# A change to a kernel

A Trainium2 kernel in raw Bass. Each change is traced through the code before it is run; then its result is given, and at the end why.

## The inputs

From the reference program:

~~~python
kernel_name = 'mk_gnn_resnorm_d4_gnn_r64_1dfcb5'
~~~

The reference program's inputs, by name, type and shape:

~~~text
x: float32 [100000, 64]
src: int32 [50000]
dst: int32 [50000]
edge_type_200: int32 [50000]
edge_weight: float32 [50000]
L0_gnn_relation_embed: float32 [200, 64]
L0_gnn_W_h: float32 [64, 256]
L0_gnn_W_t: float32 [64, 256]
L0_gnn_W_r: float32 [64, 256]
L0_gnn_att_h: float32 [4, 64]
L0_gnn_att_t: float32 [4, 64]
L0_gnn_att_r: float32 [4, 64]
L0_gnn_W_o: float32 [256, 64]
L1_gnn_W: float32 [64, 64]
L1_gnn_b: float32 [64]
L1_gnn_gamma: float32 [64]
L1_gnn_beta: float32 [64]
L2_gnn_W: float32 [3, 64, 64]
L2_gnn_bias: float32 [64]
L3_gnn_W_lin: float32 [64, 64]
L3_gnn_b_lin: float32 [64]
L3_gnn_eps: float32 [1]
L3_gnn_W1: float32 [64, 64]
L3_gnn_gamma: float32 [64]
L3_gnn_beta: float32 [64]
L3_gnn_W2: float32 [64, 64]
~~~

## The kernel

This version passes the check below. Parts that the changes do not touch are left out, as marked.

~~~python
from contextlib import ExitStack, contextmanager
import concourse.bass as bass
from concourse import mybir
P = 128
N = 100000
E = 50000
D = 64
H = 4
R = 200
BLK = 256
NBLK = 392
NP = BLK * NBLK
J = NP // P
TILES = 392
EP = TILES * P
# ... lines 16 to 75 left out
def recycle(nc):
    nc.clear_and_free_semaphores(SPENT)
    SPENT.clear()
    nc.all_engine_barrier()
# ... lines 80 to 83 left out
    def sb(name, shape, dt=F32):
        return ctx.enter_context(nc.sbuf_tensor(name, shape, dt))
# ... lines 86 to 99 left out
    t.turned = sb("turned", [Q, 3, 4, BLK])
# ... lines 101 to 126 left out
def histogram(nc, t, lo, hi):
    with ExitStack() as ctx:
        def sb(name, shape, dt=F32):
            return ctx.enter_context(nc.sbuf_tensor(name, shape, dt))
# ... lines 131 to 185 left out
        def _(pe_):
# ... lines 187 to 210 left out
            for k, source in enumerate((node[:, 0], cnt[:, 1], node[:, 1])):
                for g in range(4):
                    pe_.wait_ge(chain, 26 if k == 0 else 26 + 4 * (k - 1) + g + 1)
                    for m in range(2):
                        ins = nc.tensor.transpose(ps[0:Q, 4 + g, m * P:(m + 1) * P],
                                                  source[:, m, g * Q:(g + 1) * Q], t.ident[:])
# ... lines 217 to 231 left out
def make_keys(nc, t, key, w, lo, hi, y, flip, arrays):
    with ExitStack() as ctx:
        def sb(name, shape, dt=F32):
            return ctx.enter_context(nc.sbuf_tensor(f"mk_{name}", shape, dt))
# ... lines 236 to 249 left out
        def _(sp):
            for n, a in enumerate(arrays[0:3]):
# ... lines 252 to 284 left out
def order_keys(nc, t, key, w, y, z, flip, raw):
    with ExitStack() as ctx:
        def sb(name, shape, dt=F32):
            return ctx.enter_context(nc.sbuf_tensor(f"ok_{name}", shape, dt))
# ... lines 289 to 295 left out
        chain, turned, back = sem("chain"), sem("turned"), sem("back")
# ... lines 297 to 313 left out
        def _(dve):
# ... lines 315 to 317 left out
            def exchange(split, d, source=None):
                a, b = split(side(c.n) if source is None else source[:], d)
                if source is not None:
# ... lines 321 to 369 left out
        def _(sp):
# ... lines 371 to 376 left out
            for o in range(2):
                rows = t.ordered[o, 0:EP].rearrange("(p j) -> p j", p=P)
                after = t.ordered[o, TILES:TILES + EP].rearrange("(p j) -> p j", p=P)
                sp.dma_start(raw[:, o, 1:TILES + 1], rows).then_inc(loaded, 16)
                sp.dma_start(raw[:, o, TILES + 1:TILES + 2], after[:, 0:1], allow_slow_non_contiguous=True).then_inc(loaded, 16)
                sp.dma_start(raw[1:P, o, 0:1], rows[0:P - 1, TILES - 1:TILES], allow_slow_non_contiguous=True).then_inc(loaded, 16)
            sp.wait_ge(loaded, 96)
def read_keys(nc, t, raw):
    with ExitStack() as ctx:
# ... lines 386 to 388 left out
        chain = ctx.enter_context(semaphore(nc, "rk_chain"))
# ... lines 390 to 414 left out
        def sb(name, shape, dt=F32):
            return ctx2.enter_context(nc.sbuf_tensor(name, shape, dt))
# ... lines 417 to 429 left out
    def sb(name, shape, dt=F32):
        return ctx.enter_context(nc.sbuf_tensor(name, shape, dt))
# ... lines 432 to 464 left out
def segment_scan(nc, t, name, factor, adds, outs, reverse, biggest=False):
    C = len(adds)
# ... lines 467 to 471 left out
    with ExitStack() as ctx:
        ends = ctx.enter_context(nc.sbuf_tensor(f"{name}_ends", [P, 2, C], F32))
        across = ctx.enter_context(nc.sbuf_tensor(f"{name}_across", [C, 4, P], F32))
        into = ctx.enter_context(nc.sbuf_tensor(f"{name}_into", [P, C], F32))
        whole = ctx.enter_context(nc.sbuf_tensor(f"{name}_whole", [P, 1], F32))
        ps = ctx.enter_context(nc.psum_tensor(f"{name}_ps", [P, 3, 512], F32))
        chain = ctx.enter_context(semaphore(nc, f"{name}_chain"))
        turned = ctx.enter_context(semaphore(nc, f"{name}_turned"))
        block = ctx.enter_context(nc.Block())
        @block.vector
        def _(dve):
# ... lines 483 to 498 left out
            c.link(nc.vector.tensor_copy(into[:], ps[:, 2, 0:C]))
            for k in range(C):
                c.link(nc.vector.tensor_tensor_scan(way(outs[k]), way(factor), way(adds[k]), into[:, k:k + 1],
# ... lines 502 to 509 left out
def to_tiles(nc, t, name, rows, outs):
    F = len(rows)
    with ExitStack() as ctx:
# ... lines 513 to 515 left out
        turned = ctx.enter_context(semaphore(nc, f"{name}_turned"))
# ... lines 517 to 536 left out
def edge_fields(nc, t):
    with ExitStack() as ctx:
        def sb(name, shape, dt=F32):
            return ctx.enter_context(nc.sbuf_tensor(name, shape, dt))
# ... lines 541 to 554 left out
        with ExitStack() as c2:
            ps = c2.enter_context(nc.psum_tensor("field_ps", [P, 3, 512], F32))
            chain = c2.enter_context(semaphore(nc, "field_chain"))
# ... lines 558 to 560 left out
            turned = c2.enter_context(semaphore(nc, "firsts_turned"))
# ... lines 562 to 584 left out
            def _(dve):
# ... lines 586 to 591 left out
                for k, runs in enumerate((t.runs_s, t.runs_t)):
                    nc.vector.tensor_tensor(runs[:, 1:TILES], keys[:, k, 2:TILES + 1], keys[:, k, 1:TILES], ALU.is_equal)
                    c.link(nc.vector.memset(runs[:, 0:1], 0.0))
                for k, (last, put) in enumerate(((t.last_s, t.put_s), (last_t, t.put_t))):
# ... lines 596 to 612 left out
                for k, (span, node) in enumerate(((t.span_s, t.fix_node_s), (t.span_t, t.fix_node_t))):
                    first, after = keys[:, k, 1:2], keys[:, k, TILES + 1:TILES + 2]
# ... lines 615 to 623 left out
                    c.link(nc.vector.tensor_tensor(a, first, after, ALU.is_equal))
# ... lines 625 to 635 left out
    with ExitStack() as ctx:
        tmp = ctx.enter_context(nc.sbuf_tensor("dinv_tmp", [P, 2, TILES], F32))
        chain = ctx.enter_context(semaphore(nc, "dinv_chain"))
        root = ctx.enter_context(semaphore(nc, "dinv_root"))
# ... lines 640 to 664 left out
def weights(nc, ctx, t, w):
    def sb(name, shape, dt=F32):
        return ctx.enter_context(nc.sbuf_tensor(name, shape, dt))
# ... lines 668 to 686 left out
    with ExitStack() as c2:
# ... lines 688 to 705 left out
        def part(table, m):
            return table.rearrange("(p j) w -> p j w", p=P)[:, m * (J // XC):(m + 1) * (J // XC), :]
# ... lines 708 to 716 left out
        for h in (0, 1):
            half = slice(h * D, (h + 1) * D)
            loads.append((wo4[half], w["L0_gnn_W_o"].rearrange("(h k) d -> k h d", h=H)))
            for n, a in enumerate((w["L1_gnn_W"], w["L2_gnn_W"][0], w["L2_gnn_W"][2], w["L3_gnn_W1_T"], w["L3_gnn_W2_T"])):
                loads.append((stack[half, n, :], a))
            for n, a in enumerate((w["L1_gnn_b"], w["L2_gnn_bias"], w["L3_gnn_b_lin"])):
                loads.append((brow[0:1, n, half], a))
            for n, a in enumerate((w["L3_gnn_gamma"], w["L3_gnn_beta"])):
                loads.append((t.gb3[half, n:n + 1], a.rearrange("o d -> d o")))
            for n, a in enumerate((w["L0_gnn_att_h"], w["L0_gnn_att_t"], w["L0_gnn_att_r"])):
# ... lines 727 to 823 left out
def edge_scores(nc, t, x):
    with ExitStack() as ctx:
        def sb(name, shape, dt=F32):
            return ctx.enter_context(nc.sbuf_tensor("sc_" + name, shape, dt))
# ... lines 828 to 843 left out
        gathered, turned, xt_ready = sems("gathered"), sems("turned"), sems("xt_ready")
# ... lines 845 to 886 left out
        def _(act):
            @skewed(act, PAIRS, 1)
            def _(ago):
                for i, u in ago(1):
                    for q in range(4):
# ... lines 892 to 894 left out
                        for b, (lo, hi) in enumerate(parts):
# ... lines 896 to 899 left out
                    for b, (lo, hi) in enumerate(parts):
# ... lines 901 to 903 left out
        def _(dve):
# ... lines 905 to 908 left out
            def _(ago):
                for i, u in ago(0):
# ... lines 911 to 913 left out
                    for b, (lo, hi) in enumerate(parts):
# ... lines 915 to 927 left out
        def _(pe):
            @skewed(pe, PAIRS, 1)
            def _(ago):
# ... lines 931 to 937 left out
                for i, u in ago(1):
                    pe.wait_ge(xt_ready[u], i + 1)
                    def project(q):
# ... lines 941 to 943 left out
                        for b, (lo, hi) in enumerate(parts):
# ... lines 945 to 947 left out
                    def score(q):
# ... lines 949 to 952 left out
                        for b, (lo, hi) in enumerate(parts):
# ... lines 954 to 965 left out
                    for b, (lo, hi) in enumerate(parts):
# ... lines 967 to 970 left out
def edge_softmax(nc, t):
    with ExitStack() as ctx:
        def sb(name, shape, dt=F32):
            return ctx.enter_context(nc.sbuf_tensor("sm_" + name, shape, dt))
# ... lines 975 to 1012 left out
        with ExitStack() as c2:
            chain = c2.enter_context(semaphore(nc, "sm_chain"))
# ... lines 1015 to 1021 left out
def edge_pass(nc, t, name, kind, runs, span, fix, table=None, idx=None, put=None, target=None):
    heads = kind in ("heads", "heads_out")
    W = H * D if heads else D
    G = table.shape[1] if table is not None else 0
    O = target.shape[1]
    turned = kind in ("heads_out", "cheb2")
    C = {"heads_out": 2, "cheb2": 1}.get(kind, 0)
# ... lines 1029 to 1033 left out
    banks = kind == "heads" and table is not None
    with ExitStack() as ctx:
        def sb(n, shape, dt=F32):
            return ctx.enter_context(nc.sbuf_tensor(f"{name}_{n}", shape, dt))
# ... lines 1038 to 1051 left out
        if table is not None:
            got = sb("got", [P, RING, CT, G])
        if heads and table is not None:
# ... lines 1055 to 1092 left out
        def _(pool):
            def gather(n):
# ... lines 1095 to 1103 left out
                for c in range(CT):
                    at = bass.IndirectOffsetOnAxis(idx[:, n * CT + c:n * CT + c + 1], 0)
                    if heads:
                        pool.indirect_dma_start(out=got[:, u, c, :], out_offset=None, in_=table, in_offset=at,
                                                bounds_check=EP - 1, oob_is_err=False).then_inc(gathered[u], 16)
                    else:
                        pool.indirect_dma_start(out=got[:, u, c, :], out_offset=None, in_=table, in_offset=at
# ... lines 1111 to 1118 left out
            if table is None:
                payload_rows(nc, t, t.raw, 1, range(UNDER_HOP), t.got_t)
            if table is not None:
# ... lines 1122 to 1151 left out
        def _(dve):
# ... lines 1153 to 1156 left out
            if heads and table is not None:
# ... lines 1158 to 1161 left out
            def _(ago):
                for i, u in ago(0):
                    at = bass.ds(order(i, u) * CT, CT)
                    if table is not None:
# ... lines 1166 to 1168 left out
                    if heads:
# ... lines 1170 to 1172 left out
                        if table is None:
# ... lines 1174 to 1208 left out
                    if kind == "gin":
                        dve.wait_ge(gt_done, order(i, u) + 1)
                        wait(dve, lin_done, order(i, u) - 1)
                        for b, (lo, hi) in enumerate(parts):
# ... lines 1213 to 1252 left out
        def _(act):
            if kind == "gin":
                act.dma_start(lin[D:D + 1, :], t.b_lin).then_inc(setup, 16)
            if heads and table is not None:
# ... lines 1257 to 1260 left out
            def _(i):
                for u in range(RING):
# ... lines 1263 to 1270 left out
                    if heads and table is not None:
# ... lines 1272 to 1282 left out
                    if turned:
                        act.wait_ge(rt_done, order(i, u) + 1)
                        past(act, product, i, u, 1)
                        for m in range(C):
                            for b, (lo, hi) in enumerate(parts):
# ... lines 1288 to 1332 left out
def attention(nc, t):
    recycle(nc)
    tables = (t.edges_a, t.edges_b)
    edge_pass(nc, t, "hop0", "heads", t.runs_s, t.span_s, t.fix_edge, target=tables[0])
    for k in range(1, 4):
        recycle(nc)
        a, b = tables[(k - 1) % 2], tables[k % 2]
        edge_pass(nc, t, f"hop{k}", "heads", t.runs_s, t.span_s, t.fix_edge, table=a, idx=t.next_col, target=b)
    recycle(nc)
    edge_pass(nc, t, "hop4", "heads_out", t.runs_s, t.span_s, t.fix_node_s, table=tables[1], idx=t.next_col, put=t.put_s, target=t.sum0)
T = 14
# ... lines 1344 to 1346 left out
def chunk(table, i, u, width=D):
    return table[0:NP, :].rearrange("(p j) w -> p j w", p=P)[:, bass.ds((i * 2 + u) * T, T), 0:width]
# ... lines 1349 to 1352 left out
def dense_pass(nc, t, name, kind, src, add, weight, outs, bias=None, x1=None):
    gathered_in = kind in ("round", "join")
    with ExitStack() as ctx:
        def sb(n, shape, dt=F32):
            return ctx.enter_context(nc.sbuf_tensor(f"{name}_{n}", shape, dt))
# ... lines 1358 to 1370 left out
        if bias is not None:
            biases = 2 if kind == "join" else 1
# ... lines 1373 to 1375 left out
        banks = 1 if kind == "join" else 2
# ... lines 1377 to 1379 left out
        turned, gt_ready, product = sems("turned"), sems("gt_ready"), sems("product")
# ... lines 1381 to 1384 left out
        if kind == "join":
# ... lines 1386 to 1400 left out
        deep = {"first": 5, "cheb": 5, "round": 7, "join": 9}[kind]
        @block.sync
        def _(sp):
            @skewed(sp, STEPS, deep)
            def _(ago):
# ... lines 1406 to 1414 left out
                if kind == "join":
# ... lines 1416 to 1440 left out
        def _(pool):
# ... lines 1442 to 1446 left out
            @skewed(pool, STEPS, SHIFT if kind != "join" else JOIN + 1)
            def _(ago):
# ... lines 1449 to 1456 left out
                if gathered_in:
                    for i, u in ago(SHIFT):
                        pool.wait_ge(scaled[u], i + 1)
                        nc.gpsimd.tensor_tensor(v[:, u], v[:, u], per_feature((beta if kind == "join" else t.beta1)[:]),
# ... lines 1461 to 1467 left out
        def _(dve):
            if bias is not None:
                c = Chain(dve, bias_chain)
                if kind == "join":
# ... lines 1472 to 1475 left out
                    blocks += [(grow[:, q], t.rows[0:1, bias, q], t.gamma1[0:1], gmean[0:1, 2 + n:3 + n])
                               for n, (_, q) in enumerate(halves)]
# ... lines 1478 to 1501 left out
            @skewed(dve, STEPS, {"first": SHIFT, "cheb": NORM, "round": SHIFT, "join": JOIN}[kind])
            def _(ago):
# ... lines 1504 to 1508 left out
                if kind == "join":
# ... lines 1510 to 1528 left out
                for i, u in ago(NORM):
# ... lines 1530 to 1536 left out
                    if kind == "join":
# ... lines 1538 to 1568 left out
                if kind == "join":
# ... lines 1570 to 1581 left out
        def _(pe):
            if bias is not None:
                ins = nc.tensor.matmul(ps_t[0:3, 0, 0:P], t.ones[0:1, 0:3], t.rows[0:1, bias, :], start=True, stop=True)
                if kind == "join":
# ... lines 1586 to 1590 left out
            def _(ago):
                for i, u in ago(TURN):
# ... lines 1593 to 1596 left out
                    if kind == "join":
# ... lines 1598 to 1604 left out
                for i, u in ago(PROD):
# ... lines 1606 to 1615 left out
                    if kind == "join":
# ... lines 1617 to 1620 left out
                    if kind == "join":
# ... lines 1622 to 1624 left out
        def _(act):
            @skewed(act, STEPS, JOIN if kind == "join" else NORM)
            def _(ago):
# ... lines 1628 to 1630 left out
                if kind == "join":
# ... lines 1632 to 1634 left out
                for i, u in ago(TURN):
                    act.wait_ge(turned[u], i + 1)
                    wait(act, (g_product if kind == "join" else product)[u], i)
# ... lines 1638 to 1647 left out
                if kind == "join":
# ... lines 1649 to 1652 left out
def node_degrees(nc, t):
    with ExitStack() as c2:
# ... lines 1655 to 1657 left out
        chain = c2.enter_context(semaphore(nc, "deg_chain"))
        root = c2.enter_context(semaphore(nc, "deg_root"))
# ... lines 1660 to 1688 left out
        def sb(n, shape, dt=F32):
            return ctx.enter_context(nc.sbuf_tensor(f"bn_{n}", shape, dt))
# ... lines 1691 to 1700 left out
        loaded, g_ready, turned, gt_ready, product = sems("loaded"), sems("g_ready"), sems("turned"), sems("gt_ready"), sems("product")
# ... lines 1702 to 1779 left out
        def sb(n, shape, dt=F32):
            return ctx.enter_context(nc.sbuf_tensor(f"last_{n}", shape, dt))
# ... lines 1782 to 1873 left out
CHUNKS = TILES // T
OWN = D + 3
def round_tensors(nc, ctx, t):
    def sb(name, shape, dt=F32):
        return ctx.enter_context(nc.sbuf_tensor(name, shape, dt))
# ... lines 1879 to 1884 left out
    shared = sb("payload_or_bias_rows", [P, CHUNKS, P])
# ... lines 1886 to 1899 left out
    t.own1 = dram("own1", [NP, D + 2])
    t.xt1 = dram("xt1", [NP, D + 2])
    t.state = [None] + [dram(f"state{k}", [NP + EP + P, D]) for k in (1, 2, 3)]
# ... lines 1903 to 1905 left out
def round_weights(nc, t, w):
    with ExitStack() as ctx:
        def sb(n, shape, dt=F32):
            return ctx.enter_context(nc.sbuf_tensor("rw_" + n, shape, dt))
# ... lines 1910 to 1913 left out
        rows = sb("rows", [1, 8, D])
        split, rest = sb("split", [3, 3, D], BF16), sb("rest", [3, 3, D])
        ps = ctx.enter_context(nc.psum_tensor("rw_ps", [P, 2, 512], F32))
        blank, padded, loaded, chain, turned, spread, kept, placed = (sem(n) for n in (
            "blank", "padded", "loaded", "chain", "turned", "spread", "kept", "placed"))
        block = ctx.enter_context(nc.Block())
        @block.sync
        def _(sp):
            sp.wait_ge(blank, 1)
            for k in (1, 2, 3):
                sp.dma_start(t.state[k][NP + EP:NP + EP + P, :], t.tail[:, 0:D]).then_inc(padded, 16)
            sp.dma_start(t.x2[NP:NP + P, :], t.tail[:]).then_inc(padded, 16)
            for h in range(2):
                half = slice(h * D, (h + 1) * D)
                sp.dma_start(cols[half, 0:1], w["L1_gnn_gamma"].rearrange("o d -> d o"), allow_slow_non_contiguous=True).then_inc(loaded, 16)
                sp.dma_start(cols[half, 1:2], w["L1_gnn_beta"].rearrange("o d -> d o"), allow_slow_non_contiguous=True).then_inc(loaded, 16)
            sp.wait_ge(chain, 26)
            sp.dma_start(t.bias_scratch.rearrange("(o r) d -> o r d", o=1), rows[:, 0:6, :]).then_inc(kept, 16)
            sp.wait_ge(kept, 16)
            for k in range(3):
                for n in range(T):
                    sp.dma_start(t.bt[2 * n:2 * n + 2, k, n * D:(n + 1) * D], t.bias_scratch[2 * k:2 * k + 2, :]).then_inc(placed, 16)
            sp.wait_ge(placed, 16 * 3 * T)
            sp.wait_ge(padded, 64)
        @block.tensor
        def _(pe):
            pe.wait_ge(loaded, 64)
            nc.tensor.matmul(ps[0:1, 0, 0:D], cols[0:D, 1:2], t.dense1[0:D, 0:D], start=True, stop=True).then_inc(turned, 1)
            pe.wait_ge(chain, 26)
            for k, row in enumerate((1, 6, 7)):
                ins = nc.tensor.matmul(ps[0:3, 1, k * D:(k + 1) * D], t.ones[0:1, 0:3], rows[:, row, :], start=True, stop=True)
            ins.then_inc(spread, 1)
        @block.vector
        def _(dve):
            nc.vector.memset(t.tail[:], 0.0).then_inc(blank, 1)
            nc.vector.memset(t.bt[:], 0.0)
            nc.vector.memset(t.gw[:], 0.0)
            nc.vector.memset(t.ones3[:], 1.0)
            c = Chain(dve, chain)
            c.link(nc.vector.memset(rows[:], 0.0))
            dve.wait_ge(loaded, 64)
            c.link(nc.vector.tensor_scalar(t.dense1g[:], t.dense1[:], cols[:, 0:1], None, ALU.mult))
            dve.wait_ge(turned, 1)
            c.link(nc.vector.tensor_copy(rows[:, 2, :], ps[0:1, 0, 0:D]))
            c.link(nc.vector.tensor_copy(rows[:, 1, :], t.rows[0:1, 0, 0:D]))
            c.link(nc.vector.tensor_copy(rows[:, 3, :], t.rows[0:1, 0, 0:D]))
            c.link(nc.vector.tensor_tensor(rows[:, 6, :], rows[:, 2, :], rows[:, 3, :], ALU.add))
            halves = [(slice(h * D, (h + 1) * D), slice(h * D, (h + 1) * D)) for h in range(2)]
            made = [(t.gw[p, q], t.dense1g[p, q], t.gamma1[p], mean[p, 0:1]) for p, q in halves]
            made += [(rows[:, 4 + n, :], rows[:, 2 + n, :], t.gamma1[0:1], mean[0:1, 1 + n:2 + n]) for n in range(2)]
            for out, given, gamma, m in made:
                c.link(nc.vector.tensor_tensor(out, given, gamma, ALU.mult))
                c.link(nc.vector.tensor_reduce(m, out, AX.X, ALU.add))
                c.link(nc.vector.tensor_scalar(m, m, 1.0 / D, None, ALU.mult))
                c.link(nc.vector.tensor_scalar(out, out, m, None, ALU.subtract))
            c.link(nc.vector.tensor_tensor(rows[:, 7, :], rows[:, 4, :], rows[:, 5, :], ALU.add))
            c.link(nc.vector.tensor_reduce(mean[:, 4:5], t.beta1[:], AX.X, ALU.add))
            c.link(nc.vector.tensor_scalar(mean[:, 4:5], mean[:, 4:5], 1.0 / D, None, ALU.mult))
            c.link(nc.vector.tensor_scalar(t.beta_c[:], t.beta1[:], mean[:, 4:5], None, ALU.subtract))
            dve.wait_ge(spread, 1)
            for m in range(3):
                c.link(nc.vector.tensor_copy(rest[:, 0, :], ps[0:3, 1, m * D:(m + 1) * D]))
                for k in range(3):
                    c.link(nc.vector.tensor_copy(split[:, k, :], rest[:, k, :]))
                    if k < 2:
                        c.link(nc.vector.tensor_tensor(rest[:, k + 1, :], rest[:, k, :], split[:, k, :], ALU.subtract))
                c.link(nc.vector.tensor_scalar(rest[:, 0, :], split[:, 0, :], t.ident[0:3, 0:1], None, ALU.mult))
                for k in (1, 2):
                    c.link(nc.vector.scalar_tensor_tensor(rest[:, k, :], split[:, k, :], t.ident[0:3, k:k + 1],
# ... lines 1983 to 1995 stand in the diff
        def sem(n):
            return ctx.enter_context(semaphore(nc, f"{name}_{n}"))
        def sems(n, count=2):
            return [sem(f"{n}{u}") for u in range(count)]
        def psum(n, shape):
            return ctx.enter_context(nc.psum_tensor(f"{name}_{n}", shape, F32))
        got = sb("got", [P, 4, CT, G])
        acc = sb("acc", [P, 2, T, CW])
        mine = sb("own", [P, 2, T, OWN if first else D])
        gx = sb("gx", [P, 2, T, D])
        runs_now = sb("runs_now", [P, 2, T])
        rows_now = sb("rows_now", [2 * T, 2, P])
        if first:
# ... lines 2009 to 2015 stand in the diff
        yt = sb("yt", [P, 2, T, D + 1 if tjoin else D])
        if nps:
            y = sb("y", [P, 2, T, D + 1 if njoin else D])
        if joins:
            x1, r = (sb(n, [P, 2, T, D]) for n in ("x1", "r"))
            v, rsq = (sb(n, [P, T, D]) for n in ("v", "rsq"))
            rstat = sb("rstat", [P, 2, 4, T])
            ps_g = psum("ps_g", [P, 2, 1024])
        ps_t = psum("ps_t", [P, nb, 1024])
        ps_v = psum("ps_v", [P, nb, 1024])
        gathered, linked, copied = sems("gathered", 4), sem("linked"), sems("copied", 4)
        own_ok, runs_ready, g_ready = sems("own_ok"), sems("runs_ready"), sems("g_ready")
        own_made, q_ready, s_ready, own_used = sems("own_made"), sems("q_ready"), sems("s_ready"), sems("own_used")
        own_stored, g_stored, cols_ready, rows_ready = sems("own_stored"), sems("g_stored"), sems("cols_ready"), sems("rows_ready")
        rows_turned, cleared = sems("rows_turned"), sem("cleared")
        in0_ok, y_stored = sems("in0_ok", units), sems("y_stored", units)
        turned, gt_ready, product, sq_ready, summed = (sems(n) for n in ("turned", "gt_ready", "product", "sq_ready", "summed"))
        var_ready, root_ready, inv_ready, fac_ready = (sems(n) for n in ("var_ready", "root_ready", "inv_ready", "fac_ready"))
        y_ready = sems("y_ready", units)
        if joins:
            x1_ok, scaled, shifted, r_ready, rsq_ready, r_summed, r_var, r_root, r_inv = (sems(n, units) for n in (
                "x1_ok", "scaled", "shifted", "r_ready", "rsq_ready", "r_summed", "r_var", "r_root", "r_inv"))
        if tjoin:
            put_done = sems("put_done")
        sp_passed = sem("sp_passed")
        block = ctx.enter_context(nc.Block())
        TURN, PROD, NORM = (1, 2, 3) if nps else (0, 0, 0)
        JOIN = NORM + 2 if joins and nps else NORM
        SQUARE = JOIN - 1 if nps else JOIN
        DEEP = JOIN + 1 if nps else JOIN
        def is_t(u):
            return u % (nps + 1) == nps
        def sub(u):
            return u // (nps + 1)
        def joined(u):
            return tjoin if is_t(u) else njoin
        def order(i, u):
            return i * (units // 2) + u // 2
        def back(i, u, n):
            return i + (u - n) // units if (u - n) // units else i, (u - n) % units
        def valid(i):
            return not isinstance(i, int) or i >= 0
        def after(eng, stage, i, u):
            if valid(i):
                eng.wait_ge(stage[u % 2], order(i, u) + 1)
        def after_join(eng, stage, i, u):
            if valid(i):
                eng.wait_ge(stage[u], i + 1)
        def back_to(i, u, step, kind):
            i, u = back(i, u, step)
            while not kind(u):
                i, u = back(i, u, step)
            return i, u
        def n_back(i, u, n):
            for _ in range(n):
                i, u = back_to(i, u, 1, lambda w: not is_t(w))
            return i, u
# ... lines 2073 to 2083 stand in the diff
            return tab[base:base + EP, :].rearrange("(p j) w -> p j w", p=P)[:, columns(i, s), 0:width]
        def main_product(u):
            if not joins:
                return ps_v[:, u % 2, 0:TD]
            return ps_v[:, 0, 0:TD] if joined(u) else ps_g[:, u % 2, 0:TD]
        def tiles(flat):
            return flat.rearrange("p (t d) -> p t d", t=T)
        @block.gpsimd
        def _(pool):
            idx = t.t_row_s if first else t.comb_src
            def gather(j):
                i, s, at = j // 2, j % 2, (first_chunk + j) * T
                if first:
                    wait(pool, own_stored[s], i * 16)
                    for c in range(T):
                        pool.indirect_dma_start(out=mine[:, s, c, 0:D + 2], out_offset=None, in_=own,
                                                in_offset=bass.IndirectOffsetOnAxis(t.t_row_d[:, at + c:at + c + 1], 0)
                                                ).then_inc(own_ok[s], 16)
                for b in range(2):
                    n = 2 * s + b
                    if first:
                        wait(pool, copied[n], i)
                    else:
                        wait(pool, linked, (i * 4 + n - 3) * CT)
                    for c in range(b * CT, (b + 1) * CT):
                        pool.indirect_dma_start(out=got[:, n, c - b * CT, :], out_offset=None, in_=table,
                                                in_offset=bass.IndirectOffsetOnAxis(idx[:, at + c:at + c + 1], 0)
                                                ).then_inc(gathered[n], 16)
            def scatter(j):
                i, s, at = j // 2, j % 2, (first_chunk + j) * T
                pool.wait_ge(y_ready[s * (nps + 1) + nps], i + 1)
                for c in range(T):
                    pool.indirect_dma_start(out=t_out, out_offset=bass.IndirectOffsetOnAxis(t.put_t[:, at + c:at + c + 1], 0),
                                            in_=yt[:, s, c, :], in_offset=None, bounds_check=NP - 1,
                                            oob_is_err=False).then_inc(put_done[s], 16)
            for j in range(chunks + 1):
                if j < chunks:
                    gather(j)
                if tjoin and j > 0:
                    scatter(j - 1)
            if tjoin:
                for s in range(2):
                    pool.wait_ge(put_done[s], steps * 16 * T)
        @block.sync
        def _(sp):
            @staged(sp, steps, units, DEEP)
            def _(ago):
# ... lines 2131 to 2137 stand in the diff
                        wait(sp, g_ready[s], i)
                        sp.sem_inc(sp_passed, 1)
                        sp.dma_start(mine[:, s], edges(own, i, s, D, NP)).then_inc(own_ok[s], 16)
                for i, u in ago(TURN):
                    s = sub(u)
                    if is_t(u):
                        sp.wait_ge(g_ready[s], i + 1)
                        sp.sem_inc(sp_passed, 1)
                        sp.dma_start(edges(t.g_rows, i, s, D), gx[:, s]).then_inc(g_stored[s], 16)
                        if first:
                            sp.wait_ge(own_used[s], i + 1)
                            sp.sem_inc(sp_passed, 1)
                            sp.dma_start(edges(t.own_t, i, s, OWN), mine[:, s]).then_inc(own_stored[s], 16)
                for i, u in ago(PROD):
                    if joined(u):
                        after_join(sp, r_ready, *back_to(i, u, 2, joined))
                        sp.sem_inc(sp_passed, 1)
                        source = edges(t.own_t, i, sub(u), D) if is_t(u) else nodes(t.own1, i, u, D)
                        sp.dma_start(x1[:, slot(u)], source).then_inc(x1_ok[u], 16)
                for i, u in ago(DEEP):
                    s = sub(u)
                    if is_t(u) and not tjoin:
                        sp.wait_ge(y_ready[u], i + 1)
                        sp.sem_inc(sp_passed, 1)
                        sp.dma_start(edges(t_out, i, s, D, NP), yt[:, s]).then_inc(y_stored[u], 16)
                    elif not is_t(u):
                        sp.wait_ge(y_ready[u], i + 1)
                        sp.sem_inc(sp_passed, 1)
                        sp.dma_start(nodes(n_out, i, u, D + 1 if njoin else D), y[:, slot(u)]).then_inc(y_stored[u], 16)
            for u in range(units):
                if not (is_t(u) and tjoin):
                    sp.wait_ge(y_stored[u], steps * 16)
            for s in range(2):
                sp.wait_ge(g_stored[s], steps * 16)
                if first:
                    sp.wait_ge(own_stored[s], steps * 16)
        @block.vector
        def _(dve):
            def half(i, s, b):
                n = 2 * s + b
                dve.wait_ge(gathered[n], (i + 1) * 16 * CT)
                if b == 0:
                    dve.wait_ge(runs_ready[s], i + 1)
                    wait(dve, g_ready[s], i)
                for c in range(CT):
                    at = b * CT + c
                    before = acc[:, s, at - 1, :] if at else acc[:, 1 - s, T - 1, :]
                    if isinstance(i, int) and i == 0 and s == 0 and at == 0:
                        before = t.tail[:, 0:CW]
                    wait(dve, linked, (i * 4 + n) * CT + c)
                    nc.vector.scalar_tensor_tensor(acc[:, s, at, :], before, runs_now[:, s, at:at + 1], got[:, n, c, 0:CW],
                                                   ALU.mult, ALU.add).then_inc(linked, 1)
                if first:
                    nc.vector.tensor_copy(t.comb_src[:, bass.ds((first_chunk + i * 2 + s) * T + b * CT, CT)],
                                          got[:, n, :, D + 1]).then_inc(copied[n], 1)
            def finish(i, u):
                s = sub(u)
                at = columns(i, s)
                dve.wait_ge(own_ok[s], (i + 1) * 16 * (T if first else 1))
                wait(dve, g_stored[s], i * 16)
                after(dve, turned, i - 1, u)
                dve.wait_ge(linked, (i * 4 + 2 * s + 2) * CT)
                if first:
                    dis = mine[:, s, :, D]
                    wait(dve, rows_ready[s], i)
                    nc.vector.scalar_tensor_tensor(gx[:, s], mine[:, s, :, 0:D], 1.0, per_node(dis), ALU.mult,
                                                   ALU.mult).then_inc(own_made[s], 1)
                    nc.vector.reciprocal(q[:, s], dis).then_inc(q_ready[s], 1)
                    nc.vector.tensor_copy(t.dis_t[:, at], dis)
# ... lines 2207 to 2217 left out
            def y_free(i, u):
                if is_t(u) and tjoin:
                    wait(dve, put_done[sub(u)], i * 16 * T)
# ... lines 2221 to 2226 left out
            def result(i, u):
                return yt[:, sub(u)] if is_t(u) else y[:, slot(u)]
            if first_chunk == 0:
                nc.vector.memset(t.tail[:], 0.0).then_inc(cleared, 1)
                dve.wait_ge(cleared, 1)
            def variance(i, u):
                k = u % 2
                after(dve, sq_ready, i, u)
                nc.vector.tensor_reduce(stat[:, k, 0, :], sq[:, k], AX.X, ALU.add).then_inc(summed[k], 1)
                after(dve, summed, i, u)
                if is_t(u):
                    nc.vector.scalar_tensor_tensor(stat[:, k, 1, :], stat[:, k, 0, :], 1.0 / D, t.epsdeg_t[:, columns(i, sub(u))],
# ... lines 2239 to 2241 left out
            def norm(i, u):
                k, s = u % 2, sub(u)
                after(dve, root_ready, i, u)
                nc.vector.reciprocal(stat[:, k, 3, :], stat[:, k, 2, :]).then_inc(inv_ready[k], 1)
                after(dve, inv_ready, i, u)
# ... lines 2247 to 2268 left out
            def r_norm(i, u):
                if joined(u):
# ... lines 2271 to 2275 left out
                    dinv = t.dinv_t[:, columns(i, sub(u))] if is_t(u) else t.dinv[:, bass.ds(n_chunk(i, u) * T, T)]
# ... lines 2277 to 2279 left out
            def front(i, u):
                if is_t(u):
                    if nps == 0:
                        half(i, sub(u), 0)
                    half(i, sub(u), 1)
                    finish(i, u)
                elif is_t(u + 1):
                    half(i, sub(u), 0)
            @staged(dve, steps, units, JOIN)
            def _(ago):
                order_of_work = ((NORM, variance), (JOIN, r_variance), (0, front), (NORM, norm), (JOIN, r_norm))
                if nps == 0:
# ... lines 2292 to 2295 left out
            dve.wait_ge(linked, chunks * T)
            nc.vector.tensor_copy(t.tail[:, 0:CW], acc[:, 1, T - 1, :])
        @block.tensor
        def _(pe):
            @staged(pe, steps, units, PROD)
            def _(ago):
                for i, u in ago(TURN):
                    k, s = u % 2, sub(u)
# ... lines 2304 to 2309 left out
                    after(pe, gt_ready, *back(i, u, nb))
# ... lines 2311 to 2318 left out
                for i, u in ago(PROD):
                    k, s = u % 2, sub(u)
                    after(pe, gt_ready, i, u)
                    if is_t(u):
                        pe.wait_ge(rows_ready[s], i + 1)
                    plain = first if is_t(u) else n_in is t.own1
                    outs = [(main_product(u), t.dense1 if plain else t.dense1g, 0 if plain else 1)]
                    if joined(u):
                        outs.append((ps_g[:, k, 0:TD], t.gw, 2))
                        after(pe, sq_ready, *back_to(i, u, 1, joined))
# ... lines 2329 to 2346 left out
        def _(act):
            def fetch(i, s):
                base = (first_chunk + i * 2 + s) * T
# ... lines 2350 to 2354 left out
            def refetch(i, u):
                if is_t(u):
                    fetch(i + 1, sub(u))
            def root(i, u):
                k = u % 2
                after(act, var_ready, i, u)
# ... lines 2361 to 2365 left out
            def take_turned(i, u):
                k = u % 2
                after(act, turned, i, u)
                after(act, product, *back(i, u, 2))
                if is_t(u):
                    kept = t.rows_t[:, bass.ds(first_chunk + i * 2 + sub(u), 1), :].rearrange("k o p -> k (o p)")
                    if first:
                        act.wait_ge(rows_turned[sub(u)], i + 1)
                        nc.scalar.copy(kept, ps_t[0:2 * T, u % nb, TD:TD + P])
                        kept = ps_t[0:2 * T, u % nb, TD:TD + P]
                    nc.scalar.copy(rows_now[:, sub(u)], kept).then_inc(rows_ready[sub(u)], 1)
                nc.scalar.copy(gt[:, k], ps_t[:, u % nb, 0:TD]).then_inc(gt_ready[k], 1)
            def square(i, u):
                k = u % 2
                after(act, product, i, u)
                after(act, summed, *back(i, u, 2))
# ... lines 2382 to 2389 left out
            def _(ago):
                order_of_work = ((TURN, refetch), (NORM, root), (JOIN, root_r), (TURN, take_turned), (PROD, square), (SQUARE, square_r))
                if nps == 0:
# ... lines 2393 to 2396 left out
def fix_pass(nc, t, name, kind, t_out):
    first, join = kind == "first", kind == "join"
    W = D + 1 if first else D
    which = {"first": 0, "mid": 1, "join": 1}[kind]
    with ExitStack() as ctx:
        def sb(n, shape, dt=F32):
            return ctx.enter_context(nc.sbuf_tensor(f"{name}_{n}", shape, dt))
# ... lines 2404 to 2410 left out
        y = sb("y", [P, D + 1 if join else D])
        ps = ctx.enter_context(nc.psum_tensor(f"{name}_ps", [P, 5, 512], F32))
        got, chain, into, turned, copied, rows_turned, rows_ok, product, squared, root, done = (sem(n) for n in (
            "got", "chain", "into", "turned", "copied", "rows_turned", "rows_ok", "product", "squared", "root", "done"))
        block = ctx.enter_context(nc.Block())
        links = {"first": 7, "mid": 1, "join": 1}[kind]
        @block.gpsimd
        def _(pool):
# ... lines 2419 to 2423 left out
            pool.wait_ge(chain, links + (10 if join else 6))
            rows = t.fix_node_t if join else t.fix_into
            pool.indirect_dma_start(out=t_out, out_offset=bass.IndirectOffsetOnAxis(rows[:, 0:1], 0), in_=y[:], in_offset=None
# ... lines 2427 to 2429 left out
        def _(pe):
            nc.tensor.matmul(ps[:, 0, 0:W], t.span_t[:], t.tail[:, 0:W], start=True, stop=True).then_inc(into, 1)
# ... lines 2432 to 2438 left out
                pe.wait_ge(rows_ok, 1)
            wts = t.dense1 if first else t.dense1g
            nc.tensor.matmul(ps[:, 3, 0:D], t.fix_rows[:], t.bt[0:2, which, 0:D], start=True, stop=False, skip_group_check=True)
            ins = nc.tensor.matmul(ps[:, 3, 0:D], gt[:], wts[0:D, 0:D], start=False, stop=True, skip_group_check=True)
            if join:
                nc.tensor.matmul(ps[:, 4, 0:D], t.fix_rows[:], t.bt[0:2, 2, 0:D], start=True, stop=False, skip_group_check=True)
                ins = nc.tensor.matmul(ps[:, 4, 0:D], gt[:], t.gw[0:D, 0:D], start=False, stop=True, skip_group_check=True)
            ins.then_inc(product, 1)
        @block.scalar
        def _(act):
            act.wait_ge(turned, 1)
            nc.scalar.copy(gt[:], ps[0:D, 2, 0:P]).then_inc(copied, 1)
            if first:
                act.wait_ge(rows_turned, 1)
                nc.scalar.copy(t.fix_rows[:], ps[0:2, 1, 0:P]).then_inc(rows_ok, 1)
            act.wait_ge(product, 1)
            nc.scalar.activation(sq[:], ps[:, 3, 0:D], ACT.Square).then_inc(squared, 1)
            act.wait_ge(chain, links + 2)
            nc.scalar.activation(stat[:, 2:3], stat[:, 1:2], ACT.Sqrt).then_inc(root, 1)
            if join:
                act.wait_ge(chain, links + 6)
                nc.scalar.activation(sq[:], v[:], ACT.Square).then_inc(squared, 1)
                act.wait_ge(chain, links + 8)
                nc.scalar.activation(stat[:, 6:7], stat[:, 5:6], ACT.Sqrt).then_inc(root, 1)
        @block.vector
        def _(dve):
            c = Chain(dve, chain)
            dve.wait_ge(into, 1)
            dve.wait_ge(got, 32 if first else 16)
            if first:
                dis = t.fix_own[:, D:D + 1]
                c.link(nc.vector.tensor_copy(stat[:, 0:1], t.fix_edge_t[:]))
                c.link(nc.vector.tensor_scalar(t.fix_into[:], stat[:, 0:1], float(NP), None, ALU.add))
                c.link(nc.vector.reciprocal(t.fix_q[:, 1:2], dis))
                c.link(nc.vector.tensor_tensor(t.fix_q[:, 0:1], t.fix_own[:, D + 2:D + 3], ps[:, 0, D:D + 1], ALU.add))
                c.link(nc.vector.tensor_tensor(t.fix_eps[:], t.fix_q[:, 1:2], t.fix_q[:, 1:2], ALU.mult))
                c.link(nc.vector.tensor_scalar(t.fix_eps[:], t.fix_eps[:], EPS, None, ALU.mult))
            c.link(nc.vector.tensor_tensor(g[:], g[:], ps[:, 0, 0:D], ALU.add))
            dve.wait_ge(squared, 1)
            c.link(nc.vector.tensor_reduce(stat[:, 0:1], sq[:], AX.X, ALU.add))
            c.link(nc.vector.scalar_tensor_tensor(stat[:, 1:2], stat[:, 0:1], 1.0 / D, t.fix_eps[:], ALU.mult, ALU.add))
            dve.wait_ge(root, 1)
            c.link(nc.vector.reciprocal(stat[:, 3:4], stat[:, 2:3]))
            if not join:
                c.link(nc.vector.tensor_tensor(stat[:, 3:4], stat[:, 3:4], t.fix_own[:, D:D + 1], ALU.mult))
                c.link(nc.vector.tensor_copy(v[:], ps[:, 3, 0:D]))
                c.link(nc.vector.tensor_scalar(y[:], v[:], stat[:, 3:4], None, ALU.mult))
            else:
                c.link(nc.vector.tensor_scalar(v[:], ps[:, 4, 0:D], stat[:, 3:4], None, ALU.mult))
                c.link(nc.vector.tensor_tensor(v[:], v[:], t.beta_c[:], ALU.add))
                c.link(nc.vector.tensor_tensor(v[:], v[:], t.fix_own[:, 0:D], ALU.add))
                dve.wait_ge(squared, 2)
                c.link(nc.vector.tensor_reduce(stat[:, 4:5], sq[:], AX.X, ALU.add))
                c.link(nc.vector.tensor_scalar(stat[:, 5:6], stat[:, 4:5], 1.0 / D, EPS, ALU.mult, ALU.add))
                dve.wait_ge(root, 2)
                c.link(nc.vector.reciprocal(stat[:, 7:8], stat[:, 6:7]))
                nc.vector.tensor_copy(y[:, D:D + 1], t.fix_own[:, D + 1:D + 2])
                c.link(nc.vector.tensor_scalar(y[:, 0:D], v[:], stat[:, 7:8], None, ALU.mult))
def target_rows(nc, t):
    with ExitStack() as ctx:
        mask, part_of = (ctx.enter_context(nc.sbuf_tensor(f"tr_{n}", [P, 2, TILES], F32)) for n in ("choice", "choice_parts"))
        source = ctx.enter_context(nc.sbuf_tensor("tr_source", [P, TILES], F32))
        chain = ctx.enter_context(semaphore(nc, "tr_chain"))
        block = ctx.enter_context(nc.Block())
        @block.vector
        def _(dve):
            c = Chain(dve, chain)
            choose(nc, c, t, 1, t.raw, 1, ((0, source[:]),), mask, part_of)
            nc.vector.tensor_copy(t.t_row_s[:, 0:TILES], source[:])
def gcn_rounds(nc, t):
    recycle(nc)
# ... lines 2510 to 2523 stand in the diff
    fix_pass(nc, t, "fix4", "join", t.x2)
def node_tensors(nc, ctx, t):
    def sb(name, shape, dt=F32):
        return ctx.enter_context(nc.sbuf_tensor(name, shape, dt))
    def dram(name, shape, dt=F32):
        return nc.dram_tensor(name, shape, dt).ap()
    t.dis = sb("dis", [P, J])
    t.dinv = sb("dinv", [P, J])
    t.real = sb("real", [P, J])
    t.bn = sb("bn", [P, 2])
    t.x2 = dram("x2", [NP + P, D + 1])
    t.x3 = dram("x3", [NP, D])
    t.z1t = dram("z1t", [2 * STEPS, P, TD])
def four_layers(nc, w, out):
    SPENT.clear()
    with ExitStack() as ctx:
        t = tensors(nc, ctx)
        add_tensors(nc, ctx, t)
        node_tensors(nc, ctx, t)
        round_tensors(nc, ctx, t)
        constants(nc, t)
        sort_edges(nc, ctx, t, w)
        round_weights(nc, t, w)
        edge_fields(nc, t)
        edge_scores(nc, t, w["x"])
        edge_softmax(nc, t)
        attention(nc, t)
        recycle(nc)
        node_degrees(nc, t)
        dense_pass(nc, t, "first", "first", w["x"], t.sum0, t.dense0, [t.own1, t.xt1])
        gcn_rounds(nc, t)
        recycle(nc)
        edge_pass(nc, t, "cheb1", "cheb1", t.runs_s, t.span_s, t.fix_edge, table=t.x2, idx=t.t_col, target=t.cheb_rows)
        recycle(nc)
        edge_pass(nc, t, "cheb2", "cheb2", t.runs_s, t.span_s, t.fix_node_s, table=t.cheb_rows, idx=t.next_col, put=t.put_s, target=t.sum_s)
        recycle(nc)
        dense_pass(nc, t, "chebd", "cheb", t.x2, t.sum_s, t.dense2, [t.x3], bias=1)
        recycle(nc)
        edge_pass(nc, t, "gin", "gin", t.runs_s, t.span_s, t.fix_node_s, table=t.x3, idx=t.t_col, put=t.put_s, target=t.sum_s)
        recycle(nc)
        gin_first(nc, t, t.x3, t.sum_s, t.z1t)
        gin_last(nc, t, t.x3, t.z1t, out)
def kernel(**inputs):
    import numpy as np
    import concourse.bacc as bacc
    from concourse.bass_utils import run_bass_kernel_spmd
    a = {k: np.asarray(v) for k, v in inputs.items()}
    def halves(v, pad):
        out = np.full(EP, pad, v.dtype)
        out[:E] = v
        return np.ascontiguousarray(out.reshape(2, P, HCOL).transpose(1, 0, 2).reshape(P, TILES))
    x = np.zeros((NP, D), a["x"].dtype)
    x[:N] = a["x"]
    arrays = {"x": x, "src": halves(a["src"], N), "dst": halves(a["dst"], N),
              "etype": halves(a["edge_type_200"], 0), "weight": halves(a["edge_weight"], 0)}
    for k, v in a.items():
        if k.startswith("L"):
            if k in ("L3_gnn_W_lin", "L3_gnn_W1", "L3_gnn_W2"):
                arrays[k + "_T"] = np.ascontiguousarray(v.T)
            else:
                arrays[k] = np.ascontiguousarray(v.reshape(1, -1) if v.ndim == 1 else v)
    nc = bacc.Bacc("TRN2", target_bir_lowering=False, num_devices=1)
    w = {}
    for name, v in arrays.items():
        w[name] = nc.dram_tensor(f"in_{name}", v.shape, mybir.dt.from_np(v.dtype), kind="ExternalInput").ap()
    out = nc.dram_tensor("out", [NP, D], F32, kind="ExternalOutput").ap()
    four_layers(nc, w, out)
    r = run_bass_kernel_spmd(nc, [{f"in_{name}": v for name, v in arrays.items()}], core_ids=[0])
    return r.results[0]["out"][:N]
~~~

## The check

Each version is built for the chip and then run in the instruction-level simulator with its race detector on. The run must end, and the outputs must be finite and agree with the reference within bounds. A version can fail by a data race, a semaphore race, a deadlock, NaN or inf, wrong values, a read of memory that it has not written, or a refusal by the build. The simulator fills memory that was never written with NaN and refuses most reads of bytes that still belong to an earlier tile.

## Change 1, to the kernel above

~~~diff
--- before.py
+++ after.py
@@ -1983,13 +1983,14 @@
                                                           rest[:, k - 1, :], ALU.mult, ALU.add))
                 c.link(nc.vector.tensor_copy(t.brow[:, m, :].rearrange("k (t d) -> k t d", t=T),
                                              rest[:, 2, :].unsqueeze(1).to_broadcast([3, T, D])))
-def round_pass(nc, t, name, first_chunk, chunks, tkind, table, own, nps, nkind, n_in, n_out, t_out):
+def round_pass(nc, t, name, first_chunk, chunks, tkind, table, own, nps, nkind, n_in, n_out, t_out, first_node=0):
     steps, units = chunks // 2, 2 * (nps + 1)
     first, tjoin, njoin = tkind == "first", tkind == "join", nps > 0 and nkind == "join"
     joins = tjoin or njoin
     G = D + 2 if first else D
     CW = D + 1 if first else D
     nb = 1 if joins else 2
+    ahead = 2 if nps == 1 else 4
     with ExitStack() as ctx:
         def sb(n, shape, dt=F32):
             return ctx.enter_context(nc.sbuf_tensor(f"{name}_{n}", shape, dt))
@@ -2009,7 +2010,7 @@
             q = sb("q", [P, 2, T])
             sq_cols = sb("sq_cols", [P, 2, T, 2])
         if nps:
-            in0 = sb("in0", [P, 4, T, D])
+            in0 = sb("in0", [P, ahead, T, D])
         gt = sb("gt", [P, 2, TD])
         sq = sb("sq", [P, 2, T, D])
         stat = sb("stat", [P, 2, 4, T])
@@ -2073,11 +2074,13 @@
         def columns(i, s):
             return bass.ds((first_chunk + i * 2 + s) * T, T)
         def n_chunk(i, u):
-            return (i * 2 + sub(u)) * nps + u % (nps + 1)
+            return (i * 2 + sub(u)) * nps + u % (nps + 1) + first_node
         def slot(u):
+            if nps == 1:
+                return sub(u)
             return u % (nps + 1) % 2 if nps else u % 2
         def n_slot(u):
-            return (sub(u) * nps + u % (nps + 1)) % 4
+            return (sub(u) * nps + u % (nps + 1)) % ahead
         def nodes(tab, i, u, width):
             return tab[0:NP, :].rearrange("(p j) w -> p j w", p=P)[:, bass.ds(n_chunk(i, u) * T, T), 0:width]
         def edges(tab, i, s, width, base=0):
@@ -2131,7 +2134,7 @@
                 for i, u in ago(0):
                     s = sub(u)
                     if not is_t(u):
-                        after(sp, turned, *n_back(i, u, 4))
+                        after(sp, turned, *n_back(i, u, ahead))
                         sp.sem_inc(sp_passed, 1)
                         sp.dma_start(in0[:, n_slot(u)], nodes(n_in, i, u, D)).then_inc(in0_ok[u], 16)
                     elif not first:
@@ -2510,14 +2513,16 @@
     target_rows(nc, t)
     round_pass(nc, t, "r1a", 0, CHUNKS // 2, "first", t.xt1, t.own1, 4, "step", t.own1, t.state[1], t.state[1])
     recycle(nc)
-    round_pass(nc, t, "r1b", CHUNKS // 2, CHUNKS // 2, "first", t.xt1, t.own1, 4, "step", t.state[1], t.state[2], t.state[1])
+    round_pass(nc, t, "r1b", CHUNKS // 2, CHUNKS // 4, "first", t.xt1, t.own1, 4, "step", t.state[1], t.state[2], t.state[1])
+    recycle(nc)
+    round_pass(nc, t, "r1c", 3 * CHUNKS // 4, CHUNKS // 4, "first", t.xt1, t.own1, 4, "step", t.state[2], t.state[3], t.state[1])
     recycle(nc)
     fix_pass(nc, t, "fix1", "first", t.state[1])
     recycle(nc)
-    round_pass(nc, t, "r2", 0, CHUNKS, "mid", t.state[1], t.state[1], 2, "step", t.state[2], t.state[3], t.state[2])
+    round_pass(nc, t, "r2", 0, CHUNKS, "mid", t.state[1], t.state[1], 1, "join", t.state[3], t.x2, t.state[2])
     fix_pass(nc, t, "fix2", "mid", t.state[2])
     recycle(nc)
-    round_pass(nc, t, "r3", 0, CHUNKS, "mid", t.state[2], t.state[2], 2, "join", t.state[3], t.x2, t.state[3])
+    round_pass(nc, t, "r3", 0, CHUNKS, "mid", t.state[2], t.state[2], 1, "join", t.state[3], t.x2, t.state[3], CHUNKS)
     fix_pass(nc, t, "fix3", "mid", t.state[3])
     recycle(nc)
     round_pass(nc, t, "r4", 0, CHUNKS, "join", t.state[3], t.state[3], 0, "step", None, None, t.x2)
~~~

### Trace

1. The diff, hunk by hunk.
 - Signature: `round_pass` gains `first_node=0`, and `ahead = 2 if nps == 1 else 4`.
 - `in0` goes from 4 to `ahead` slots.
 - `n_chunk` adds `first_node`. `slot` returns `sub(u)` when `nps == 1`. `n_slot` is taken modulo `ahead`.
 - The SP load of `in0` waits on `turned` for the unit `ahead` node units back.
 - In `gcn_rounds`, r1b shrinks from `CHUNKS // 2` to `CHUNKS // 4` chunks. A new r1c runs `CHUNKS // 4` chunks from `3 * CHUNKS // 4`, reading `state[2]` and writing `state[3]`. r2 becomes nps 1 with a "join" node side from `state[3]` to `x2`. r3 becomes nps 1 with `first_node` = `CHUNKS`.

2. Constants. `TILES = 392` and `T = 14` give `CHUNKS = TILES // T` = 28. J = NP // P = 100352 / 128 = 784 columns, which is 56 node chunks of 14. r1a has 14 chunks, so `steps, units = chunks // 2, 2 * (nps + 1)` gives 7 steps and 10 units. It covers 7 * 2 * 4 = 56 node chunks, exactly all of them.

3. `in0` with nps 1. Units are 0 (node), 1 (edge), 2 (node), 3 (edge). `n_slot` gives (0*1+0)%2 = 0 for u = 0 and (1*1+0)%2 = 1 for u = 2. Can a load overwrite a slot still being transposed? For u = 0, i = 1, `n_back(1, 0, 2)` steps to (0, 2), then (0, 0). The wait is `turned[0] >= order(0,0)+1` = 1, and (0,0) is the previous user of slot 0. For u = 2, i = 1, two node units back is (0, 2), with order 0*2+1 = 1 and a wait of 2. The previous user of slot 1 is covered, so the question closes.

4. `slot` with nps 1. The old form `u % (nps + 1) % 2` would give 0 for both node units, and the new form gives 0 and 1. `x1` and `y` have two slots on axis 1. For joined units 0 and 2, the x1 load waits `after_join(sp, r_ready, *back_to(i, u, 2, joined))`. Starting from u = 2, two back is (i, 0). Starting from (1, 0), two back is (0, 2). Is the slot's former user (0, 0) also finished? `r_ready[2]` at step 0 follows `r_ready[0]` at step 0 if VectorE produces them in unit order. The producing line is left out, so this protection is not fully visible.

5. PSUM with nps 1 and a join. `main_product` uses `ps_v[:, 0]` for joined units and `ps_g[:, u % 2]` for others. Joined units have u % 2 = 0 and their second product goes to `ps_g[:, 0]`, while edge units 1 and 3 use `ps_g[:, 1]`. Each bufferful is 14*64 = 896 columns within 1024 fp32, hence two banks of its own. The joined and edge products therefore do not share a bank.

6. Space. r2 now has the join buffers that r3 already had, and `in0` drops from 4 slots to 2. Each slot is 14*64*4 = 3584 bytes, so the new r2 and r3 are smaller than the old r3 in this respect. r1b and r1c allocate what the old r1b did. No operand changes engine or memory kind.

7. `first_node` in r3: `n_chunk` runs from 28 to 13*2+1+28 = 55. The last column range is 770 to 783, inside J = 784. r2 covers 0 to 27, so the two join passes together cover x2.

8. r1b in the new form: `chunks` = 28 // 4 = 7. That is odd, and `steps` = 7 // 2 = 3. Which loops go by steps and which by chunks? The `@staged(dve, steps, units, JOIN)` and `@staged(pe, steps, ...)` loops go by 3 steps of two edge chunks, so 6 chunks. The Pool loop `for j in range(chunks + 1): if j < chunks: gather(j)` goes by 7.

9. Pool by hand in r1b. For j = 0 to 5, (i, s) runs from (0,0) to (2,1). For j = 6, i = 3 and s = 0, so it waits for `own_stored[0]` >= 48. SP stores `mine` once per step for s = 0, so 3 * 16 = 48 arrives. Then `copied[0] >= 3` and `copied[1] >= 3` hold after three halves each. The seventh gather is issued and raises `gathered[0]` and `gathered[1]`. Does it race with a reader? The own_stored wait follows the SP's `own_used` wait and store, and the copied waits follow the combining reads in VectorE's scan order. Nothing later in the vector loop consumes this gather.

10. VectorE by hand in r1b. `half` adds one to `linked` per tile: `for c in range(CT)` with `.then_inc(linked, 1)`. The halves address `b * CT + c` over T tiles, so 2 * CT = 14 and CT = 7. `front` calls `half(i, s, 0)` at the unit before an edge unit and `half(i, s, 1)` at the edge unit. After step 0 (s = 0 and 1) `linked` = 28. After step 1 it is 56, and after step 2, the last, it is 84.

11. After the staged loop VectorE executes `dve.wait_ge(linked, chunks * T)`, which is 7 * 14 = 98. Could another increment supply the missing 14? `linked` is raised only in `half`; its other printed uses are waits. A further call of `half` would need i = 3, which the 3-step staged loop does not produce. In the old r1b the numbers match: 14 * 14 = 196 against 7 steps * 28 = 196. In r1a they still match. In r1b the semaphore stops at 84, short of 98.

12. VectorE is the only engine that raises `linked`, and it is the one waiting, so it never leaves the wait. The block's other engines can drain: SP waits `y_stored[u] >= steps * 16` = 48, which fits three steps. The kernel does not get past r1b.

13. Beyond that point, r1b covers 3 * 2 * 4 = 24 of 56 node chunks and r1c the same 24. `state[2]` and `state[3]` would lack rows that r3 reads through node chunks 28 to 55, and edge chunks 20 and 27 would be unprocessed. These faults lie behind the hang.

14. Weighing: the wait of 98 against a final 84 is certain on every schedule and comes in the second pass, before r2 and r3 and their new slot arithmetic. The missing node coverage would give unwritten reads only later. The forecast is a hang in r1b at `dve.wait_ge(linked, chunks * T)`.

Verdict before the run: it deadlocks (chance of passing: 2 in 100).

### Result

The version deadlocked.

~~~text
DeadlockException: Deadlock detected!
simulate(): machine quiescent with 6 timeline(s) still parked — deadlock:
  The program has branches, so an instruction said to be still to come may never run.
  Core 0: DVE is stuck at I-22981 (TensorCopy, kernel.py:2300): r1b_linked (Sem158) is 84 and must be >= 98. Everything found on this core that adds to it has run; DVE I-22925 (TensorScalarPtr, kernel.py:2191) is the last in program order.
  Core 0: PE is stuck at I-23890 (EventSemaphore, just after kernel.py:2346): barrier_Pool_Activation_PE_DVE_SP_release (Sem97) is 0 and must be >= 1. PL I-23897 (EventSemaphore, just before kernel.py:77) would add 4, but comes 1 instruction after I-23896, where PL is stuck; 24 more instructions would add to it.
  Core 0: SP is stuck at I-23894 (EventSemaphore): barrier_Pool_Activation_PE_DVE_SP_release (Sem97) is 0 and must be >= 1. PL I-23897 (EventSemaphore, just before kernel.py:77) would add 4, but comes 1 instruction after I-23896, where PL is stuck; 24 more instructions would add to it.
  Core 0: ACT is stuck at I-23888 (EventSemaphore, just after kernel.py:2364): barrier_Pool_Activation_PE_DVE_SP_release (Sem97) is 0 and must be >= 1. PL I-23897 (EventSemaphore, just before kernel.py:77) would add 4, but comes 1 instruction after I-23896, where PL is stuck; 24 more instructions would add to it.
  ... the rest is left out
~~~

## Trying a fix

Steps 8, 10 and 11 found this fault: DVE stands at `dve.wait_ge(linked, chunks * T)` with `r1b_linked` at 84 against 98, since `CHUNKS // 4` is 7 and `steps` is 3. Step 13's missing node chunks need the same cure: even pass lengths with `chunks * nps` = 56. Equal halves of 7 chunks cannot give that, so the third node step needs its own 14-chunk pass.

~~~diff
--- before.py
+++ after.py
@@ -2514,11 +2514,11 @@
     round_pass(nc, t, "r1a", 0, CHUNKS // 2, "first", t.xt1, t.own1, 4, "step", t.own1, t.state[1], t.state[1])
     recycle(nc)
-    round_pass(nc, t, "r1b", CHUNKS // 2, CHUNKS // 4, "first", t.xt1, t.own1, 4, "step", t.state[1], t.state[2], t.state[1])
-    recycle(nc)
-    round_pass(nc, t, "r1c", 3 * CHUNKS // 4, CHUNKS // 4, "first", t.xt1, t.own1, 4, "step", t.state[2], t.state[3], t.state[1])
+    round_pass(nc, t, "r1b", CHUNKS // 2, CHUNKS // 2, "first", t.xt1, t.own1, 4, "step", t.state[1], t.state[2], t.state[1])
     recycle(nc)
     fix_pass(nc, t, "fix1", "first", t.state[1])
     recycle(nc)
-    round_pass(nc, t, "r2", 0, CHUNKS, "mid", t.state[1], t.state[1], 1, "join", t.state[3], t.x2, t.state[2])
+    round_pass(nc, t, "r2a", 0, CHUNKS // 2, "mid", t.state[1], t.state[1], 4, "step", t.state[2], t.state[3], t.state[2])
+    recycle(nc)
+    round_pass(nc, t, "r2b", CHUNKS // 2, CHUNKS // 2, "mid", t.state[1], t.state[1], 2, "join", t.state[3], t.x2, t.state[2])
     fix_pass(nc, t, "fix2", "mid", t.state[2])
     recycle(nc)
~~~

All pass lengths are now 14 or 28, so `linked` ends at `chunks * T`. r1a, r1b and r2a each cover 56 node chunks; r2b joins chunks 0 to 27 and r3 joins 28 to 55. r2b takes its scan carry from `t.tail`, as r1b does, and allocates what the old r3 did. The risks are left-out "mid" lines that ignore `first_chunk`, and r3's one-node form with two slots, which has not yet run. Chance of passing: 77 in 100.

The patched version passed the check.

The pass bears out that even pass lengths clear the hang and that, with 56 node chunks for each node step, no row gap is left; it was not run on a chip. The patch cures the fault, but r1c goes, the third node step moves into r2a, and r2b joins with nps 2, so only r3 keeps the one-node form. "needs its own 14-chunk pass" is too strong: 8 chunks at nps 7 also make 56, given fitting slots. `chunks // 2` still accepts an odd count unguarded.

## Why change 1 failed

The rule comes from the code and the message: a wait above the sum of all its increments never ends. Before the change the halves were 14 chunks, an even count, so twice `steps` equalled `chunks` and the closing wait was met. Lowering that wait would only remove this hang, since chunk 20 would stay unscanned. A chip would hang too; the Trainium skill's hang guide lists unsatisfiable semaphore waits as a cause.

The trace in hindsight. The trace's forecast was right. Steps 8, 10 and 11 decide it, and they hold. Step 13 is incomplete: with node chunks 0 to 23 written, "rows that r3 reads through node chunks 28 to 55" leaves out 24 to 27, which r2 reads first (not run). Even 7 full chunks at nps 4 would cover only 28 of 56. The patched version has neither that gap nor the skipped edge chunks 20 and 27. Step 4 rests on a left-out `r_ready` producer; the failing run stopped in r1b, but the patched version ran r3 with nps 1 and two slots without a reported race, which supports the order without showing the line. Step 10 infers `CT` = 7 from the halves, which the 84 supports.

To carry over. When a change splits a pass into smaller calls, recompute every floor-divided trip count and compare its total increments with the final waits, which may use the undivided count. Then check that the shortened passes still cover all the rows that later passes read.
